# A change to a kernel

A Trainium2 kernel in raw Bass. Each change is traced through the code before it is run; then its result is given, and at the end why.

## The inputs

From the reference program:

~~~python
kernel_name = 'mk_adaln_d1_jaxref_r8_cde214'
_drawn_inputs = setup_inputs
def setup_inputs(seed: int=0):
    np.random.seed(seed)
    _w = jnp.asarray
    def _L0_attn_setup():
        import math
        import jax, jax.numpy as jnp
        import numpy as np
        N_HEADS = 16
        D_EMBED = 128
        key = jax.random.key(seed)
        ks = jax.random.split(key, 5)
        b, l, d = (2, 256, D_EMBED)
        return {'x': jax.random.normal(ks[0], (b, l, d), dtype=jnp.float32), 'w_in': jax.random.normal(ks[1], (3 * d, d), dtype=jnp.float32) * 0.02, 'b_in': jax.random.normal(ks[2], (3 * d,), dtype=jnp.float32) * 0.02, 'w_out': jax.random.normal(ks[3], (d, d), dtype=jnp.float32) * 0.02, 'b_out': jax.random.normal(ks[4], (d,), dtype=jnp.float32) * 0.02}
    _L0_attn_in = _L0_attn_setup()
    def _L0_ffn_setup():
        import jax, jax.numpy as jnp
        import numpy as np
        B, S, D, E, F = (2, 256, 128, 14, 256)
        key = jax.random.key(seed)
        k = jax.random.split(key, 4)
        h = jax.random.normal(k[0], (B, S, D), dtype=jnp.float32)
        router_w = jax.random.normal(k[1], (D, E), dtype=jnp.float32) * 0.02
        w1 = jax.random.uniform(k[2], (E, D, F), dtype=jnp.float32, minval=-1.0, maxval=1.0) * float(np.sqrt(6.0 / D))
        w2 = jax.random.uniform(k[3], (E, F, D), dtype=jnp.float32, minval=-1.0, maxval=1.0) * float(np.sqrt(6.0 / F))
        b1 = jnp.zeros((E, F), dtype=jnp.float32)
        b2 = jnp.zeros((E, D), dtype=jnp.float32)
        return {'h': h, 'router_w': router_w, 'w1': w1, 'b1': b1, 'w2': w2, 'b2': b2}
    _L0_ffn_in = _L0_ffn_setup()
    _L0_c = _w((lambda *s: np.random.randn(*s).astype(np.float32) * 0.05)(32, 128))
    _L0_wmod = _w((lambda *s: np.random.randn(*s).astype(np.float32) * 0.05)(128, 6 * 128) * 128 ** (-0.5))
    _d = {'L0_attn_x': _L0_attn_in['x'], 'L0_attn_w_in': _L0_attn_in['w_in'], 'L0_attn_b_in': _L0_attn_in['b_in'], 'L0_attn_w_out': _L0_attn_in['w_out'], 'L0_attn_b_out': _L0_attn_in['b_out'], 'L0_ffn_router_w': _L0_ffn_in['router_w'], 'L0_ffn_w1': _L0_ffn_in['w1'], 'L0_ffn_b1': _L0_ffn_in['b1'], 'L0_ffn_w2': _L0_ffn_in['w2'], 'L0_ffn_b2': _L0_ffn_in['b2'], 'L0_c': _L0_c, 'L0_wmod': _L0_wmod}
    _x0 = _d['L0_attn_x']
    _d['L0_attn_x'] = jax.random.normal(jax.random.fold_in(jax.random.key(seed), 1), (32, 256, 128), dtype=_x0.dtype)
    del _x0
    return _d
def setup_inputs(seed=0):
    import zlib
    import numpy as np
    out = dict(_drawn_inputs(seed))
    spreads = {'L0_ffn_b1': (0.0, 2.0), 'L0_ffn_b2': (0.0, 2.0)}
    factors = {'L0_attn_w_in': 4.175, 'L0_attn_b_in': 8.0, 'L0_attn_w_out': 4.152, 'L0_attn_b_out': 8.0}
    for name, (base, spread) in spreads.items():
        noise = np.random.default_rng([zlib.crc32(name.encode()), seed]).standard_normal(out[name].shape)
        drawn = base * np.exp(spread * noise) if base else spread * noise
        out[name] = jnp.asarray(drawn.astype(out[name].dtype))
    for name, factor in factors.items():
        out[name] = (out[name] * factor).astype(out[name].dtype)
    return out
~~~

## The kernel

This version passes the check below. Parts that the changes do not touch are left out, as marked.

~~~python
from contextlib import ExitStack
import concourse.bass as bass
from concourse import mybir
from concourse.alu_op_type import AluOpType as ALU
F32 = mybir.dt.float32
BF16 = mybir.dt.bfloat16
I32 = mybir.dt.int32
ACT = mybir.ActivationFunctionType
AX_X = mybir.AxisListType.X
ds = bass.ds
P = 128
D = 128
B = 32
L = 256
LT = L // P
T = B * LT
NTOK = B * L
H = 16
DH = D // H
E = 14
F = 256
FH = F // P
SCALE = float(DH) ** -0.5
EPS = 1e-5
PAIRS = 8
RING = 3
HALF = H // 2
assert PAIRS * 4 == LT * H
Q_PART = [0, 1, 2, 0, 1, 0]
K_PART = [0, 0, 0, 1, 1, 2]
COMBOS = len(Q_PART)
ROWS = 8
ROOM = NTOK + P
PAD_AT = E * ROOM
H2, X2, GW, ID = 0, D, 2 * D, 3 * D
ROW = 3 * D + 1
NO_TOKEN = float(1 << 20)
SLOTS = 16
NT = T + E - 1
TURNS = NT // SLOTS
AT_W1, AT_W2, AT_OUT = 2, 4, 5
BUFS = 4
W1X = F + FH
X_LATE = 12
X_CHUNKS = [(0, 1), (1, 2), (2, 4), (4, 8)] + [(8 + 2 * n, 10 + 2 * n) for n in range(X_LATE)]
MODROWS = 5
MOD_GA, MOD_BIAS, MOD_SCALE, MOD_SHIFT, MOD_GB = range(MODROWS)
def need(eng, sem, value):
    if isinstance(value, int) and value <= 0:
        return
    eng.wait_ge(sem, value)
class Steps:
    def __init__(self, eng, sem, held):
        self.eng, self.sem, self.held, self.n = eng, sem, held, 0
    def then(self, ins):
        self.after(self.did(ins))
    def did(self, ins):
        self.n += 1
        ins.then_inc(self.sem, 1)
        return self.n
    def after(self, n, plain=False):
        self.eng.wait_ge(self.sem, n)
        if plain:
            self.plain()
    def plain(self):
        self.eng.sem_inc(self.held, 1)
class Batch:
    def __init__(self, n):
        self.n = n
    def there(self):
        return 0 <= self.n < B
    def ago(self, j):
        return Batch(self.n - j)
    def slot(self, ring):
        return self.n % ring
    def earlier(self, ring):
        return self.n // ring
    def done(self, ahead=0):
        return min(self.n + 1 + ahead, B)
RING_MOD = 6
PADS_AT = {0: range(0, 5), 1: range(5, 10), 2: range(10, E + 1)}
def over_batches(iteration, drain):
    for k in range(B):
        iteration(Batch(k))
    drain()
def in_range(j):
    return not isinstance(j, int) or 0 <= j < NT
def over_tiles(eng, step, lag):
    for s in range(SLOTS):
        step(s, s, 0)
    with eng.Fori(0, TURNS - 1) as i:
        for s in range(SLOTS):
            step(SLOTS * i + SLOTS + s, s, i + 1)
    for j in range(TURNS * SLOTS, NT + lag):
        step(j, j % SLOTS, j // SLOTS)
def build_adaln_attention_moe(nc, x, w_qkv, b_qk, b_v, w_out, b_out, router_w, w1x, w2, b2, c_t, wmod,
                              ident, before, expert_row, first_row, tile_numbers, token_numbers, out):
    with ExitStack() as ctx:
        def sb(name, shape, dt=F32):
            return ctx.enter_context(nc.sbuf_tensor(name, shape, dt))
        def ps(name, shape, dt=F32):
            return ctx.enter_context(nc.psum_tensor(name, shape, dt))
        def sem(name):
            return ctx.enter_context(nc.semaphore(name))
        def dram(name, shape, dt=F32):
            return nc.dram_tensor(name, shape, dt, kind="Internal").ap()
# ... lines 107 to 116 left out
        w_qk_s = sb("w_qk_s", [P, 2, D])
        b_qk_s = sb("b_qk_s", [P, 2, 2])
# ... lines 119 to 140 left out
        x_s = sb("x_s", [P, T, D])
# ... lines 142 to 146 left out
        mv = sb("mv", [P, 2, LT, 2])
        rstd = sb("rstd", [P, 2, 2 * LT])
        xhat1 = [sb(f"xhat1_{p}", [P, LT, D]) for p in range(2)]
        centred1 = sb("centred1", [P, LT, D])
        xhat2 = sb("xhat2", [P, LT, D])
        h_t = [sb(f"h_t{r}", [P, L]) for r in range(RING_MOD)]
        qk = sb("qk", [P, 2, L])
        rest = sb("rest", [P, 2, L])
        parts = sb("parts", [P, 2, 2, 3, L], BF16)
# ... lines 156 to 169 left out
        first = sb("first", [P, LT, E])
# ... lines 171 to 196 left out
        out_s = [out_room[:, s, :] for s in range(SLOTS)]
        scores = ps("scores", [P, RING, 1024])
        side_a = ps("side_a", [P, 512])
        side_b = ps("side_b", [P, 512])
        xhat_p = side_a[:, 0:L]
        att_p = side_a[:, 0:L]
        v_p = side_a[:, L:2 * L]
        x2_p = side_a[:, 0:L]
        h2_turn = side_b[:, 0:L]
        logit_p = side_b[:, L:L + LT * E]
        rank_p = side_b[:, L + 32:L + 32 + (LT + 1) * E]
        total_p = side_b[:, L + 32 + LT * E:L + 32 + (LT + 1) * E]
        hidden = [scores[:, 0, m * 512:m * 512 + F] for m in range(2)]
        expert_out = [scores[:, 1, m * 512:m * 512 + D] for m in range(2)]
        map_out = [side_a[0:1, n * NT:n * NT + NT] for n in range(2)]
        turned = [scores[:, 2, m * 512:m * 512 + P] for m in range(2)]
        c_loaded = sem("c_loaded")
        wmod_loaded = sem("wmod_loaded")
        w_qk_loaded = sem("w_qk_loaded")
        w_in_loaded = sem("w_in_loaded")
        stacks_set = sem("stacks_set")
        wmod_late_loaded = sem("wmod_late_loaded")
        first_q_ready = sem("first_q_ready")
        first_k_stored = sem("first_k_stored")
        b_qk_turned = sem("b_qk_turned")
        b_taken = sem("b_taken")
        w_moe_loaded = sem("w_moe_loaded")
        x_loaded = [sem(f"x_loaded{n}") for n in range(len(X_CHUNKS))]
        consts_set = sem("consts_set")
        exp_c = sem("exp_c")
        silu_done = sem("silu_done")
        weights_scaled = sem("weights_scaled")
        mod_done = sem("mod_done")
        mod_taken = sem("mod_taken")
        mod_ready = sem("mod_ready")
# ... lines 232 to 241 left out
        rstd_ready = sem("rstd_ready")
        centred = sem("centred")
        xhat1_ready = sem("xhat1_ready")
        xhat1_turned = sem("xhat1_turned")
        h_ready = sem("h_ready")
        q_done = sem("q_done")
        qk_done = sem("qk_done")
        qk_ready = sem("qk_ready")
        parts_ready = sem("parts_ready")
# ... lines 251 to 284 left out
        x_t_ready = sem("x_t_ready")
        w1_ready = sem("w1_ready")
        hid_done = sem("hid_done")
        hid_ready = sem("hid_ready")
        y_done = sem("y_done")
        y_biased = sem("y_biased")
        y_gated = sem("y_gated")
        out_ready = sem("out_ready")
        out_stored = [sem(f"out_stored{s}") for s in range(SLOTS)]
        LOADS_IN = 9
        SETS = 5
        LOADS_STACK = 2 * COMBOS
        LOADS_QK = 3
        LOADS_MOE = 3 * E // 2
        block = ctx.enter_context(nc.Block())
        def load_many(eng, row, at, n, low, high):
            return nc.values_load_multi_w_load_instructions(
                row[0:1, ds(at, n)], (eng.engine,), min_val=low, max_val=high,
                skip_runtime_bounds_check_because="counts and experts are bounded by the shapes")[1]
        def split_by(eng, steps, b):
            eng.wait_ge(qk_ready, b.done())
            need(eng, parts_stored, 16 * b.n - 16)
            if b.n == 2:
                eng.wait_ge(first_k_stored, 16)
            p = b.slot(2)
            steps.plain()
            steps.then(eng.tensor_copy(parts[:, p, :, 0, :], qk[:, :, :]))
            steps.then(eng.tensor_tensor(rest[:, :, :], qk[:, :, :], parts[:, p, :, 0, :], ALU.subtract))
            steps.plain()
            steps.then(eng.tensor_copy(parts[:, p, :, 1, :], rest[:, :, :]))
            eng.tensor_tensor(parts[:, p, :, 2, :], rest[:, :, :], parts[:, p, :, 1, :], ALU.subtract).then_inc(parts_ready, 1)
        def split_first(eng, steps, side, done):
            eng.wait_ge(qk_ready, 1)
            steps.plain()
            steps.then(eng.tensor_copy(parts[:, 0, side, 0, :], qk[:, side, :]))
            steps.then(eng.tensor_tensor(rest[:, side, :], qk[:, side, :], parts[:, 0, side, 0, :], ALU.subtract))
            steps.plain()
            steps.then(eng.tensor_copy(parts[:, 0, side, 1, :], rest[:, side, :]))
            eng.tensor_tensor(parts[:, 0, side, 2, :], rest[:, side, :], parts[:, 0, side, 1, :], ALU.subtract).then_inc(done, 1)
        def load_stacks_by(eng, p, sides):
            for side in sides:
                to, part_of = ((q_stack, Q_PART), (k_stack, K_PART))[side]
                for n, part in enumerate(part_of):
                    src = parts_dram[p, side, part].rearrange("(c g) t -> c (g t)", g=HALF)
                    eng.dma_start(to[p][n:P:ROWS, :, :].rearrange("c g t -> c (g t)"), src).then_inc(stacked[p], 16)
        @block.sync
        def _(sp):
            steps = Steps(sp, sp_held, sp_held)
            sp.dma_start(c_s[:, :], c_t).then_inc(c_loaded, 16)
            def load_x(n):
                t = slice(LT * X_CHUNKS[n][0], LT * X_CHUNKS[n][1])
                sp.dma_start(x_s[:, t, :], x_tiles[:, t, :]).then_inc(x_loaded[n], 16)
            load_x(0)
            sp.dma_start(w_qkv_s[:, :, :], w_qkv).then_inc(w_qk_loaded, 16)
            load_x(1)
            sp.dma_start(w_out_s[:, :], w_out).then_inc(w_in_loaded, 16)
# ... lines 341 to 343 left out
            def store_parts(b):
                p = b.slot(2)
                sp.wait_ge(parts_ready, b.done())
                sp.dma_start(parts_dram[p].rearrange("q s r t -> r (q s) t"),
                             parts[:, p].rearrange("r q s t -> r (q s) t")).then_inc(parts_stored, 16)
                sp.wait_ge(parts_stored, 16 * b.n + 16)
                steps.plain()
            sp.wait_ge(pad_set, 2)
            sp.wait_ge(stacks_set, 4)
            sp.wait_ge(first_q_ready, 1)
            sp.dma_start(parts_dram[0, 0].rearrange("s r t -> r s t"), parts[:, 0, 0]).then_inc(parts_stored, 16)
            sp.wait_ge(parts_stored, 16)
            steps.plain()
            load_stacks_by(sp, 0, (0,))
            load_x(3)
            store_parts(Batch(1))
            sp.wait_ge(mod_ready, 1)
            sp.dma_start(mod_rows, rows_out[:, :, :].rearrange("b r d -> b (r d)")).then_inc(mod_stored, 16)
            load_stacks_by(sp, 1, (0, 1))
            sp.wait_ge(mod_stored, 16)
            def load_late(b):
                if b.n < X_LATE:
                    load_x(len(X_CHUNKS) - X_LATE + b.n)
                k, kind = divmod(b.n - X_LATE, 2)
                if 0 <= k < E // 2:
                    e = slice(2 * k, 2 * k + 2)
                    if kind == 0:
                        sp.dma_start(w1x_s[:, e, :], w1x[:, e, :]).then_inc(w_moe_loaded, 16)
                        sp.dma_start(b2_s[:, e, :], b2[:, 2 * k * D:(2 * k + 2) * D].broadcast_to([P, 2 * D])).then_inc(w_moe_loaded, 16)
                    else:
                        sp.dma_start(w2_s[:, e, :, :], w2[:, e, :, :]).then_inc(w_moe_loaded, 16)
            def pad_front(b):
                for e in PADS_AT.get(b.n, ()):
                    sp.dma_start(table[ROOM * e:ROOM * e + P, :], pad_tile[:, :]).then_inc(pad_stored, 16)
            def iteration(b):
                load_late(b)
                r = b.slot(RING_MOD)
                sp.dma_start(mod_b[r][:, :, :], mod_rows[ds(b.n, 1), :].broadcast_to([P, MODROWS * D])).then_inc(mod_b_loaded[r], 16)
                if b.ago(-2).there():
                    store_parts(b.ago(-2))
                    sp.wait_ge(scored, PAIRS * b.n + PAIRS)
                    load_stacks_by(sp, b.slot(2), (0, 1))
                pad_front(b)
# ... lines 387 to 390 left out
            def load(j, s, turn):
                if s == 0:
                    rows_of_turn[:] = load_many(sp, tile_row, SLOTS * turn, SLOTS, 0, PAD_AT)
                need(sp, out_stored[s], 16 * turn)
                sp.dma_start(rows_in[s][:, :], table[ds(rows_of_turn[s], P), :]).then_inc(rows_loaded[s], 16)
# ... lines 396 to 398 left out
                sp.wait_ge(out_stored[s], 16 * len(range(s, NT, SLOTS)))
        @block.gpsimd
        def _(pool):
            steps = Steps(pool, pool_steps, pool_held)
            pool.memset(ones_s[:, :], 1.0).then_inc(consts_set, 1)
            pool.memset(minus_half[:, :], -0.5).then_inc(consts_set, 1)
            pool.memset(eps_s[:, :], EPS).then_inc(consts_set, 1)
            pool.memset(one_hot[:, :, :], 0.0).then_inc(consts_set, 1)
            pool.memset(batch_s[:, :], L).then_inc(consts_set, 1)
            pool.memset(pad_tile[:, 0:ID], 0.0).then_inc(pad_set, 1)
            pool.memset(pad_tile[:, ID:ROW].bitcast(I32), int(NO_TOKEN)).then_inc(pad_set, 1)
            for stack in (q_stack[1], k_stack[1]):
                pool.memset(stack[:, :, :], 0.0).then_inc(stacks_set, 1)
            pool.wait_ge(consts_set, SETS)
            def mod_row(b, r):
                return mod_b[b.slot(RING_MOD)][:, r:r + 1, :].broadcast_to([P, LT, D])
            def root(count):
                pool.wait_ge(stats, count)
                var = mv[:, :, :, 1:2].rearrange("p k t o -> p (k t o)")
                steps.then(pool.tensor_tensor(rstd[:, 0, :], var, eps_s[:, :], ALU.add))
                pool.tensor_tensor(rstd[:, 1, :], rstd[:, 0, :], minus_half[:, :], ALU.pow).then_inc(rstd_ready, 1)
            def normalise_x(b):
                x_b = x_s[:, ds(LT * b.n, LT), :]
                pool.tensor_tensor(centred1[:, :, :], x_b, mv[:, 0, :, 0:1].broadcast_to([P, LT, D]), ALU.subtract).then_inc(centred, 1)
                pool.wait_ge(rstd_ready, b.n + 1)
                pool.wait_ge(centred, b.done())
                root_of = rstd[:, 1, 0:LT].rearrange("p (t o) -> p t o", o=1).broadcast_to([P, LT, D])
                pool.tensor_tensor(xhat1[b.slot(2)][:, :, :], centred1[:, :, :], root_of, ALU.mult).then_inc(xhat1_ready, 1)
            def attention_rows(b):
                pool.wait_ge(inverted, b.done())
                need(pool, att_turned, b.n)
                def each_head(v):
                    return v.rearrange("p (n o) -> p n o", o=1).broadcast_to([P, LT * H, DH])
                pool.tensor_tensor(att[:, :, :].rearrange("p t (h d) -> p (t h) d", d=DH), each_head(exp_sum[:, b.slot(2), :]),
                                   each_head(inverse[:, :]), ALU.mult).then_inc(att_ready, 1)
            def gate(b):
                pool.wait_ge(mod_b_loaded[b.slot(RING_MOD)], 16 * b.earlier(RING_MOD) + 16)
                need(pool, projected, b.n)
                pool.tensor_tensor(w_gated[:, :], w_out_s[:, :], mod_b[b.slot(RING_MOD)][:, MOD_GA, :], ALU.mult).then_inc(gated, 1)
            def add_bias(b):
                x_b = x_s[:, ds(LT * b.n, LT), :]
                pool.tensor_tensor(x_b, x_b, mod_row(b, MOD_BIAS), ALU.add).then_inc(biased, 1)
            def modulate2(b):
                pool.wait_ge(xhat2_ready, b.done())
                steps.then(pool.tensor_tensor(h_scaled[:, :, :], xhat2[:, :, :], mod_row(b, MOD_SCALE), ALU.mult))
                pool.tensor_tensor(rows[b.slot(3)][:, :, H2:H2 + D], h_scaled[:, :, :], mod_row(b, MOD_SHIFT),
                                   ALU.add).then_inc(h2_ready, 1)
            def scatter(b):
                pool.wait_ge(weighed, b.done())
                r = b.slot(3)
                pool.tensor_tensor(rows[r][:, :, ID:ROW].bitcast(I32), token_id[:, :].rearrange("p (t o) -> p t o", o=1),
                                   batch_s[:, :].rearrange("p (t o) -> p t o", o=1), ALU.add)
                steps.then(pool.tensor_tensor(token_id[:, :], token_id[:, :], batch_s[:, :], ALU.add))
                pool.tensor_tensor(rows[r][:, :, GW:GW + D], mod_row(b, MOD_GB),
                                   weight[:, 1, :].rearrange("p (t o) -> p t o", o=1).broadcast_to([P, LT, D]),
                                   ALU.mult).then_inc(weighted, 1)
                if b.n == 0:
                    pool.wait_ge(pad_stored, 16 * (E + 1))
                pool.wait_ge(placed, b.done())
                pool.wait_ge(weighted, b.done())
                steps.plain()
                for t in range(LT):
                    pool.indirect_dma_start(table, bass.IndirectOffsetOnAxis(ap=place_i[r][:, t:t + 1], axis=0),
                                            rows[r][:, t, :], None).then_inc(scattered[r], 16)
            for n in range(2):
                root(n + 1)
                normalise_x(Batch(n))
            split_first(pool, steps, 1, parts_ready)
            root(3)
            normalise_x(Batch(2))
            split_by(pool, steps, Batch(1))
            pool.wait_ge(w_in_loaded, 16 * LOADS_IN)
            def iteration(b):
                root(b.n + 4)
                if b.ago(1).there():
                    attention_rows(b.ago(1))
                if b.ago(2).there():
                    modulate2(b.ago(2))
                if b.ago(1).there():
                    gate(b.ago(1))
# ... lines 479 to 486 left out
            def drain():
                last = Batch(B - 1)
                root(B + 4)
                modulate2(last.ago(1))
                attention_rows(last)
                gate(last)
                add_bias(last)
                scatter(last.ago(2))
                root(B + 5)
                scatter(last.ago(1))
                scatter(last)
            over_batches(iteration, drain)
            def store(j, s, turn):
                pool.wait_ge(out_ready, j + 1)
                steps.plain()
                pool.indirect_dma_start(out_rows, bass.IndirectOffsetOnAxis(ap=rows_in[s][:, ID:ROW].bitcast(I32), axis=0),
                                        out_s[s][:, :], None, bounds_check=NTOK - 1, oob_is_err=False).then_inc(out_stored[s], 16)
            over_tiles(pool, store, 0)
        @block.scalar
        def _(act):
            act.dma_start(wmod_s[:, 0:2 * D], wmod[:, 0:2 * D]).then_inc(wmod_loaded, 16)
            act.dma_start(ident_s[:, :], ident).then_inc(w_qk_loaded, 16)
            act.wait_ge(c_loaded, 16)
            act.activation(silu_s[:, 0, :], c_s[:, :], ACT.Exp, scale=-1.0).then_inc(exp_c, 1)
            act.dma_start(b_qk_s[:, 0, :], b_qk).then_inc(w_qk_loaded, 16)
            act.dma_start(wmod_s[:, 2 * D:6 * D], wmod[:, 2 * D:6 * D]).then_inc(wmod_late_loaded, 16)
            def exp_pair(b, i):
                act.wait_ge(maxed, PAIRS * b.n + i + 1)
                p, buf = b.slot(2), scores[:, (PAIRS * b.n + i) % RING, :]
                t, g = i // 4, i % 4 * 2
                for k in range(4):
                    n = t * H + k // 2 * HALF + g + k % 2
                    last = act.activation(buf[:, k * L:k * L + L], buf[:, k * L:k * L + L], ACT.Exp,
                                          bias=neg_max[:, p, n:n + 1], accum_out=exp_sum[:, p, n:n + 1])
                last.then_inc(exped, 1)
            def take_att(b):
                act.wait_ge(att_turned, b.done())
                need(act, opt_t_ready, b.n)
                act.copy(att_t[:, :], att_p).then_inc(att_t_ready, 1)
            def router_exp(b):
                act.wait_ge(below_ready, b.done())
                act.activation(exp_l[:, :, :], below[:, :, :], ACT.Exp).then_inc(expl_ready, 1)
            def iteration(b):
                for i in range(PAIRS):
                    exp_pair(b, i)
                    if i == 0 and b.ago(3).there():
                        router_exp(b.ago(3))
                    if i == 4 and b.ago(1).there():
                        take_att(b.ago(1))
            def drain():
                last = Batch(B - 1)
                router_exp(last.ago(2))
                take_att(last)
                router_exp(last.ago(1))
                router_exp(last)
                act.wait_ge(expl_ready, B)
                act.activation(gelu_first[:, :], exp_l[:, 0, 0:2], ACT.Gelu)
            act.dma_start(b_v_s[:, :], b_v.rearrange("o d -> d o")).then_inc(w_in_loaded, 16)
            act.dma_start(before_f[:, :], before).then_inc(w_in_loaded, 16)
            act.dma_start(expert_s[:, :, :], expert_row.broadcast_to([P, 3 * E])).then_inc(w_in_loaded, 16)
            act.dma_start(tile_no[:, :], tile_numbers).then_inc(w_in_loaded, 16)
            act.dma_start(token_id[:, :], token_numbers).then_inc(w_in_loaded, 16)
            act.dma_start(next_row[:, :], first_row.broadcast_to([P, E])).then_inc(w_in_loaded, 16)
            act.wait_ge(stacks_set, 4)
            act.wait_ge(parts_ready, 1)
            act.dma_start(parts_dram[0, 1].rearrange("s r t -> r s t"), parts[:, 0, 1]).then_inc(first_k_stored, 16)
            act.wait_ge(first_k_stored, 16)
            load_stacks_by(act, 0, (1,))
            over_batches(iteration, drain)
            def gelu(j, s, turn):
                if in_range(j):
                    act.wait_ge(x_turned, j + 1)
                    need(act, hid_done, j - BUFS + 1)
                    act.copy(x_t[:, s % BUFS, :], turned[s % 2]).then_inc(x_t_ready, 1)
                if in_range(j - AT_W1):
                    n, k = j - AT_W1, (s - AT_W1) % SLOTS
# ... lines 563 to 570 left out
        def _(pe):
# ... lines 572 to 576 left out
            last.then_inc(mod_done, 1)
            def late_mod():
                pe.wait_ge(wmod_late_loaded, 16)
                for n in range(2):
                    last = pe.matmul(scores[0:B, 0, n * 512:n * 512 + 3 * D], silu, wmod_s[:, n * 3 * D:(n + 1) * 3 * D], start=True, stop=True)
                last.then_inc(mod_done, 1)
            def turn_x(b):
                pe.wait_ge(xhat1_ready, b.done())
                need(pe, h_ready, b.n)
                need(pe, x2_ready, b.n - 3)
                for t in range(LT):
                    last = pe.transpose(xhat_p[:, t * P:t * P + P], xhat1[b.slot(2)][:, t, :], ident_s[:, :])
                last.then_inc(xhat1_turned, 1)
            def project_q(b):
                pe.wait_ge(h_ready, b.done())
                need(pe, qk_ready, b.n)
                need(pe, counted, b.n - 4)
                pe.matmul(side_b[:, 0:L], w_qk_s[:, 0, :], h_t[b.slot(RING_MOD)][:, :], start=True, stop=True)
            def project_k(b):
                pe.matmul(side_b[:, L:2 * L], w_qk_s[:, 1, :], h_t[b.slot(RING_MOD)][:, :], start=True, stop=True).then_inc(qk_done, 1)
            def score(b, i):
                p, c = b.slot(2), (PAIRS * b.n + i) % RING
                if i == 0:
                    pe.wait_ge(stacked[p], 16 * LOADS_STACK * b.earlier(2) + 16 * LOADS_STACK)
                need(pe, exped, PAIRS * b.n + i - RING + 1)
                t, g = i // 4, i % 4 * 2
                for j in range(2):
                    for e in range(2):
                        r = slice(64 * e, 64 * e + 64)
                        at = e * 512 + j * L
                        last = pe.matmul(scores[:, c, at:at + L], q_stack[p][r, g + j, t * P:t * P + P],
                                         k_stack[p][r, g + j, :], start=True, stop=True)
                last.then_inc(scored, 1)
            def turn_att(b):
                pe.wait_ge(att_ready, b.done())
                pe.wait_ge(h_ready, b.done(3))
                if not b.ago(-3).there():
                    need(pe, x2_ready, b.n)
                for t in range(LT):
                    last = pe.transpose(att_p[:, t * P:t * P + P], att[:, t, :], ident_s[:, :])
                last.then_inc(att_turned, 1)
            def project_v(b):
                pe.wait_ge(att_t_ready, b.done())
                pe.matmul(v_p, w_qkv_s[:, 2, :], h_t[b.slot(RING_MOD)][:, :], start=True, stop=True).then_inc(v_done, 1)
            def project_out(b):
                pe.wait_ge(opt_t_ready, b.done())
                pe.wait_ge(gated, b.done())
                for t in range(LT):
                    last = pe.matmul(x2_p[:, t * P:t * P + P], opt_t[:, t * P:t * P + P], w_gated[:, :], start=True, stop=True)
                last.then_inc(projected, 1)
            def turn_h2(b):
                pe.wait_ge(h2_ready, b.done())
                pe.wait_ge(qk_ready, b.done(4))
                if not b.ago(-4).there():
                    need(pe, counted, b.n)
                for t in range(LT):
                    last = pe.transpose(h2_turn[:, t * P:t * P + P], rows[b.slot(3)][:, t, H2:H2 + D], ident_s[:, :])
                last.then_inc(h2_turned, 1)
            def route(b):
                pe.wait_ge(h2_t_ready, b.done())
                for t in range(LT):
                    last = pe.matmul(logit_p[:, t * E:t * E + E], h2_t[:, t * P:t * P + P], router_s[:, :], start=True, stop=True)
                last.then_inc(logits_done, 1)
            def rank(b):
                pe.wait_ge(hot_ready, b.done())
                hot = one_hot[:, :, :].rearrange("p t e -> p (t e)")
                pe.matmul(rank_p, before_s[:, :], hot, start=True, stop=False, skip_group_check=True)
                pe.matmul(rank_p[:, E:3 * E], ones_s[:, :], hot[:, 0:2 * E], start=False, stop=False, skip_group_check=True)
                pe.matmul(total_p, ones_s[:, :], hot[:, 0:E], start=False, stop=True, skip_group_check=True).then_inc(ranked, 1)
            pe.wait_ge(weights_scaled, 3)
            pe.matmul(scores[:, 2, 0:2], ident_qk[:, :], b_qk_s[:, 0, :], start=True, stop=True).then_inc(b_qk_turned, 1)
            for n in range(2):
                turn_x(Batch(n))
                project_q(Batch(n))
                project_k(Batch(n))
                if n == 0:
                    late_mod()
            pe.wait_ge(b_taken, 1)
            pe.wait_ge(mod_taken, 2)
            pe.wait_ge(w_in_loaded, 16 * LOADS_IN)
            def iteration(b):
                score(b, 0)
                if b.ago(2).there():
                    project_out(b.ago(2))
                score(b, 1)
                if b.ago(3).there():
                    rank(b.ago(3))
                score(b, 2)
                if b.ago(-2).there():
# ... lines 666 to 730 left out
        def _(dve):
            steps = Steps(dve, dve_steps, dve_held)
            dve.memset(mv[:, :, :, :], 1.0)
            for stack in (q_stack[0], k_stack[0]):
                dve.memset(stack[:, :, :], 0.0).then_inc(stacks_set, 1)
            dve.wait_ge(exp_c, 1)
            steps.then(dve.tensor_scalar(silu_s[:, 0, :], silu_s[:, 0, :], 1.0, None, ALU.add))
            steps.then(dve.reciprocal(silu_s[:, 1, :], silu_s[:, 0, :]))
            dve.tensor_tensor(silu_s[:, 2, :], c_s[:, :], silu_s[:, 1, :], ALU.mult).then_inc(silu_done, 1)
            step = {}
            def sums_of_rows(src, bn, key):
                for t in range(LT):
                    last = dve.bn_stats(bn[:, t, :], src(t))
                step[key] = steps.did(last)
            def x_row(b, t):
                return x_s[:, ds(LT * b.n + t, 1), :].rearrange("p t d -> p (t d)")
            def x2_row(b, t):
                return rows[b.slot(3)][:, t, X2:X2 + D]
            def stats_x(b):
                for n, chunk in enumerate(X_CHUNKS):
                    if b.n == chunk[0]:
                        dve.wait_ge(x_loaded[n], 16)
                sums_of_rows(lambda t: x_row(b, t), bn1, "x")
            def stats_x2(b):
                dve.wait_ge(x2_ready, b.done())
                steps.plain()
                sums_of_rows(lambda t: x2_row(b, t), bn2, "rows")
            def means(of_x, of_rows, taken=0):
                if of_x:
                    need(dve, xhat1_ready, taken)
                    steps.after(step["x"], plain=True)
                    for t in range(LT):
                        last = dve.bn_aggr(mv[:, 0, t, :], bn1[:, t, :])
                if of_rows:
                    steps.after(step["rows"], plain=True)
                    for t in range(LT):
                        last = dve.bn_aggr(mv[:, 1, t, :], bn2[:, t, :])
                last.then_inc(stats, 1)
            def normalise_x2(b, count):
                dve.wait_ge(rstd_ready, count)
                need(dve, h2_ready, b.n)
                for t in range(LT):
                    last = dve.tensor_scalar(xhat2[:, t, :], x2_row(b, t), mv[:, 1, t, 0:1], rstd[:, 1, LT + t:LT + t + 1],
                                             ALU.subtract, ALU.mult)
                last.then_inc(xhat2_ready, 1)
            def own_h2(b, count):
                dve.wait_ge(h2_ready, b.n)
                for t in range(LT):
                    step["scaled"] = steps.did(dve.scalar_tensor_tensor(
                        out=h_scaled[:, t, :], in0=x2_row(b, t), scalar=mv[:, 1, t, 0:1], in1=mod_b[b.slot(RING_MOD)][:, MOD_SCALE, :],
                        op0=ALU.subtract, op1=ALU.mult))
                dve.wait_ge(rstd_ready, count)
                steps.after(step["scaled"])
                for t in range(LT):
# ... lines 785 to 788 left out
            def make_h(b):
                dve.wait_ge(xhat1_turned, b.done())
                dve.tensor_scalar(h_t[b.slot(RING_MOD)][:, :], xhat_p, scale_a[:, ds(b.n, 1)], shift_a[:, ds(b.n, 1)],
                                  ALU.mult, ALU.add).then_inc(h_ready, 1)
            def take_qk(b):
                dve.wait_ge(qk_done, b.done())
                need(dve, parts_ready, b.n)
                dve.tensor_tensor(qk[:, :, :], side_b[:, :].rearrange("p (s t) -> p s t", s=2),
                                  b_qk_s[:, 1, :].rearrange("p (s o) -> p s o", o=1).broadcast_to([P, 2, L]), ALU.add).then_inc(qk_ready, 1)
            def row_max(b, i):
                dve.wait_ge(scored, PAIRS * b.n + i + 1)
                t, g = i // 4, i % 4 * 2
                to = neg_max[:, b.slot(2), t * H:t * H + H].rearrange("p (e g) -> p e g", e=2)[:, :, g:g + 2]
                dve.tensor_reduce(to, scores[:, (PAIRS * b.n + i) % RING, :].rearrange("p (e j m) -> p e j m", e=2, j=2),
                                  AX_X, ALU.max, negate=True).then_inc(maxed, 1)
            def invert_sums(b):
                dve.wait_ge(exped, PAIRS * b.n + PAIRS)
                need(dve, att_ready, b.n)
                dve.reciprocal(inverse[:, :], exp_sum[:, b.slot(2), :]).then_inc(inverted, 1)
            def weigh_values(b):
                dve.wait_ge(v_done, b.done())
                dve.scalar_tensor_tensor(out=opt_t[:, :], in0=v_p, scalar=b_v_s[:, 0:1], in1=att_t[:, :],
                                         op0=ALU.add, op1=ALU.mult).then_inc(opt_t_ready, 1)
            def take_h2(b):
                dve.wait_ge(h2_turned, b.done())
                need(dve, logits_done, b.n)
                dve.tensor_copy(h2_t[:, :], h2_turn).then_inc(h2_t_ready, 1)
            def residual(b):
                dve.wait_ge(projected, b.done())
                dve.wait_ge(biased, b.done())
                r = b.slot(3)
                need(dve, scattered[r], 16 * LT * b.earlier(3))
                dve.tensor_tensor(rows[r][:, :, X2:X2 + D], x2_p.rearrange("p (t d) -> p t d", t=LT),
                                  x_s[:, ds(LT * b.n, LT), :], ALU.add).then_inc(x2_ready, 1)
            def bcast(v):
                return v.rearrange("p (t o) -> p t o", o=1).broadcast_to([P, LT, E])
            def per_tile(v):
                return v.rearrange("p (o e) -> p o e", o=1).broadcast_to([P, LT, E])
            logits = logit_p.rearrange("p (t e) -> p t e", t=LT)
            def highest(b):
                dve.wait_ge(logits_done, b.done())
                step["top"] = steps.did(dve.tensor_reduce(top[:, :], logits, AX_X, ALU.max))
            def compare(b):
                steps.after(step["top"])
                dve.tensor_tensor(below[:, :, :], logits, bcast(top[:, :]), ALU.subtract).then_inc(below_ready, 1)
            def candidates(b):
                dve.wait_ge(below_ready, b.done())
                step["first"] = steps.did(dve.scalar_tensor_tensor(out=first[:, :, :], in0=below[:, :, :], scalar=0.0,
                                                    in1=per_tile(expert_s[:, 0, :]), op0=ALU.is_ge, op1=ALU.mult))
            def choose(b):
                steps.after(step["first"])
                step["rank"] = steps.did(dve.tensor_reduce(rank_top[:, :], first[:, :, :], AX_X, ALU.max))
            def mark(b):
                steps.after(step["rank"])
                dve.tensor_tensor(one_hot[:, 0:LT, :], first[:, :, :], bcast(rank_top[:, :]), ALU.is_equal).then_inc(hot_ready, 1)
            def find_place(b):
                dve.wait_ge(ranked, b.done())
                step["place"] = steps.did(dve.tensor_tensor(place[:, 0], rank_p[:, 0:LT * E].rearrange("p (t e) -> p t e", t=LT),
                                                            per_tile(next_row[:, :]), ALU.add))
            def own_place(b):
                steps.after(step["place"])
                dve.tensor_tensor(next_row[:, :], next_row[:, :], total_p, ALU.add).then_inc(counted, 1)
                step["own"] = steps.did(dve.tensor_tensor(place[:, 1], place[:, 0], one_hot[:, 0:LT, :], ALU.mult))
            def note_place(b):
                steps.after(step["own"])
                dve.tensor_reduce(place_i[b.slot(3)][:, :], place[:, 1], AX_X, ALU.max).then_inc(placed, 1)
            def weigh(b):
                dve.wait_ge(expl_ready, b.done())
                step["weight"] = steps.did(dve.tensor_reduce(weight[:, 0, :], exp_l[:, :, :], AX_X, ALU.add))
            def invert_weight(b):
                steps.after(step["weight"])
                need(dve, weighted, b.n)
                dve.reciprocal(weight[:, 1, :], weight[:, 0, :]).then_inc(weighed, 1)
            stats_x(Batch(0))
            means(True, False)
            dve.wait_ge(w_qk_loaded, 16 * LOADS_QK)
            dve.tensor_copy(ident_qk[:, :].rearrange("p (e d g) -> p e d g", e=2, d=DH),
                            ident_s[:, :].rearrange("p (e g d) -> p e d g", e=2, g=HALF)).then_inc(weights_scaled, 1)
            for n in range(2):
                dve.tensor_scalar(w_qk_s[:, n, :].rearrange("p (e d g) -> p e d g", e=2, d=DH),
                                  w_qkv_s[:, n, :].rearrange("p (e g d) -> p e d g", e=2, g=HALF),
                                  (SCALE, 1.0)[n], None, ALU.mult).then_inc(weights_scaled, 1)
            dve.wait_ge(mod_done, 1)
            dve.tensor_copy(shift_a[:, :], scores[:, 1, 0:B])
            steps.then(dve.tensor_scalar(scale_a[:, :], scores[:, 1, 512:512 + B], 1.0, None, ALU.add))
            make_h(Batch(0))
            dve.wait_ge(b_qk_turned, 1)
            steps.plain()
            dve.tensor_scalar(b_qk_s[:, 1, 0:1], scores[:, 2, 0:1], SCALE, None, ALU.mult)
            steps.then(dve.tensor_copy(b_qk_s[:, 1, 1:2], scores[:, 2, 1:2]))
            dve.sem_inc(b_taken, 1)
            stats_x(Batch(1))
            dve.wait_ge(xhat1_ready, 1)
            steps.plain()
            means(True, False)
            take_qk(Batch(0))
            split_first(dve, steps, 0, first_q_ready)
            make_h(Batch(1))
            stats_x(Batch(2))
            dve.wait_ge(xhat1_ready, 2)
            steps.plain()
            means(True, False)
            dve.wait_ge(consts_set, SETS)
            def take_mod():
                dve.wait_ge(mod_done, 2)
                for n in range(2):
                    dve.tensor_copy(mod_s[:, n * 3 * D:(n + 1) * 3 * D], scores[0:B, 0, n * 512:n * 512 + 3 * D]).then_inc(mod_taken, 1)
            def modulate():
                dve.wait_ge(mod_taken, 2)
# ... lines 898 to 912 left out
            modulate()
            dve.wait_ge(xhat1_ready, 3)
            steps.plain()
            dve.tensor_copy(before_s[:, :], before_f[:, :])
            dve.tensor_scalar(next_row[:, :], next_row[:, :], float(P), None, ALU.add)
            def prepare_map():
                e_row = expert_s[0:NT, 1, :]
                of_e = e_row.rearrange("p (e o) -> p e o", o=1).broadcast_to([NT, E, E])
                than_e = e_row.rearrange("p (o e) -> p o e", o=1).broadcast_to([NT, E, E])
                dve.tensor_tensor(below_it[:, :, :], of_e, than_e, ALU.is_gt)
                dve.memset(sums_of[:, 0, :], 1.0)
                steps.then(dve.tensor_copy(sums_of[:, 1, :], e_row))
                for v in (expert_now, expert_late, tile_row):
                    steps.then(dve.memset(v[:, :], 0))
# ... lines 927 to 1040 left out
            dve.scalar_tensor_tensor(out=map_f[:, 4:5], in0=map_f[:, 0:1], scalar=tile_no[:, 0:1], in1=map_f[:, 2:3],
                                     op0=ALU.mult, op1=ALU.add).then_inc(map_set, 1)
            dve.wait_ge(map_turned, 1)
            dve.tensor_copy(expert_now[:, 0:NT], map_out[0])
            dve.tensor_copy(expert_late[:, AT_W2:NT + AT_W2], map_out[0])
            dve.tensor_scalar(tile_row[:, 0:NT], map_out[1], float(PAD_AT), None, ALU.add).then_inc(map_ready, 1)
            dve.wait_ge(map_ready, 1)
            dve.wait_ge(w_moe_loaded, 16 * LOADS_MOE)
            now, late = [], []
            def tile(j, s, turn):
# ... lines 1051 to 1054 left out
                if in_range(n):
                    dve.wait_ge(y_done, n + 1)
                    dve.tensor_tensor(y_biased_s[:, k % 2, :], expert_out[k % 2],
                                      b2_s[:, ds(late[s], 1), :].rearrange("p o d -> p (o d)"), ALU.add).then_inc(y_biased, 1)
                if in_range(j):
                    need(dve, hid_ready, j - BUFS + 1)
                    dve.tensor_copy(w1_e[:, s % BUFS, :], w1x_s[:, ds(now[s], 1), :].rearrange("p o f -> p (o f)")).then_inc(w1_ready, 1)
                if in_range(n):
                    dve.wait_ge(y_biased, n + 1)
                    dve.tensor_tensor(y_gated_s[:, k % 2, :], y_biased_s[:, k % 2, :], rows_in[k][:, GW:GW + D],
                                      ALU.mult).then_inc(y_gated, 1)
                n, k = j - AT_OUT, (s - AT_OUT) % SLOTS
                if in_range(n):
                    dve.wait_ge(y_gated, n + 1)
                    dve.tensor_tensor(out_s[k][:, :], y_gated_s[:, k % 2, :], rows_in[k][:, X2:X2 + D], ALU.add).then_inc(out_ready, 1)
            over_tiles(dve, tile, AT_OUT)
def _laid_out(inp):
# ... lines 1072 to 1098 left out
def kernel(**inputs):
# ... lines 1100 to 1105 left out
    for name, a in arrays.items():
        feeds[f"in_{name}_dram"] = a
        args.append(nc.dram_tensor(f"in_{name}_dram", a.shape, mybir.dt.from_np(a.dtype), kind="ExternalInput").ap())
    args.append(nc.dram_tensor("out_0_dram", (B, L, D), F32, kind="ExternalOutput").ap())
# ... lines 1110 to 1113 left out
~~~

## The check

Each version is built for the chip and then run in the instruction-level simulator with its race detector on. The run must end, and the outputs must be finite and agree with the reference within bounds. A version can fail by a data race, a semaphore race, a deadlock, NaN or inf, wrong values, a read of memory that it has not written, or a refusal by the build. The simulator fills memory that was never written with NaN and refuses most reads of bytes that still belong to an earlier tile. The race detector takes semaphore waits and drains, with what follows from them, as order. Queue order serves between TensorE's matmuls and transposes, except in the row-tile case below; on another engine it does not order a compute instruction's write after an earlier compute instruction's read, whatever the distance. It also counts as data races, when nothing orders them, two engines on one PSUM bank and 32-partition quadrant, reads included; two matmuls from different row tiles of one tiling mode into one bank and quadrant; and two Pool instructions in which different Q7 cores both read or both write the same 16 partitions, the cores being counted from each operand's start partition. A wait on an engine's compute instruction covers its earlier compute instructions. Most reads of SBUF or PSUM bytes last written under another tensor's name are refused, padding included.

## Change 1, to the kernel above

~~~diff
--- before.py
+++ after.py
@@ -216,6 +216,11 @@
         w_in_loaded = sem("w_in_loaded")
         stacks_set = sem("stacks_set")
         wmod_late_loaded = sem("wmod_late_loaded")
+        b_qk_loaded = sem("b_qk_loaded")
+        first_q_done = sem("first_q_done")
+        first_high = sem("first_high")
+        first_rest = sem("first_rest")
+        first_middle = sem("first_middle")
         first_q_ready = sem("first_q_ready")
         first_k_stored = sem("first_k_stored")
         b_qk_turned = sem("b_qk_turned")
@@ -294,7 +299,7 @@
         LOADS_IN = 9
         SETS = 5
         LOADS_STACK = 2 * COMBOS
-        LOADS_QK = 3
+        LOADS_QK = 2
         LOADS_MOE = 3 * E // 2
         block = ctx.enter_context(nc.Block())
         def load_many(eng, row, at, n, low, high):
@@ -313,14 +318,6 @@
             steps.plain()
             steps.then(eng.tensor_copy(parts[:, p, :, 1, :], rest[:, :, :]))
             eng.tensor_tensor(parts[:, p, :, 2, :], rest[:, :, :], parts[:, p, :, 1, :], ALU.subtract).then_inc(parts_ready, 1)
-        def split_first(eng, steps, side, done):
-            eng.wait_ge(qk_ready, 1)
-            steps.plain()
-            steps.then(eng.tensor_copy(parts[:, 0, side, 0, :], qk[:, side, :]))
-            steps.then(eng.tensor_tensor(rest[:, side, :], qk[:, side, :], parts[:, 0, side, 0, :], ALU.subtract))
-            steps.plain()
-            steps.then(eng.tensor_copy(parts[:, 0, side, 1, :], rest[:, side, :]))
-            eng.tensor_tensor(parts[:, 0, side, 2, :], rest[:, side, :], parts[:, 0, side, 1, :], ALU.subtract).then_inc(done, 1)
         def load_stacks_by(eng, p, sides):
             for side in sides:
                 to, part_of = ((q_stack, Q_PART), (k_stack, K_PART))[side]
@@ -355,11 +352,11 @@
             sp.wait_ge(parts_stored, 16)
             steps.plain()
             load_stacks_by(sp, 0, (0,))
-            load_x(3)
             store_parts(Batch(1))
             sp.wait_ge(mod_ready, 1)
             sp.dma_start(mod_rows, rows_out[:, :, :].rearrange("b r d -> b (r d)")).then_inc(mod_stored, 16)
             load_stacks_by(sp, 1, (0, 1))
+            load_x(3)
             sp.wait_ge(mod_stored, 16)
             def load_late(b):
                 if b.n < X_LATE:
@@ -408,7 +405,7 @@
             pool.memset(pad_tile[:, 0:ID], 0.0).then_inc(pad_set, 1)
             pool.memset(pad_tile[:, ID:ROW].bitcast(I32), int(NO_TOKEN)).then_inc(pad_set, 1)
             for stack in (q_stack[1], k_stack[1]):
-                pool.memset(stack[:, :, :], 0.0).then_inc(stacks_set, 1)
+                pool.memset(stack[:, :, :].bitcast(F32), 0.0).then_inc(stacks_set, 1)
             pool.wait_ge(consts_set, SETS)
             def mod_row(b, r):
                 return mod_b[b.slot(RING_MOD)][:, r:r + 1, :].broadcast_to([P, LT, D])
@@ -460,10 +457,9 @@
                 for t in range(LT):
                     pool.indirect_dma_start(table, bass.IndirectOffsetOnAxis(ap=place_i[r][:, t:t + 1], axis=0),
                                             rows[r][:, t, :], None).then_inc(scattered[r], 16)
-            for n in range(2):
-                root(n + 1)
-                normalise_x(Batch(n))
-            split_first(pool, steps, 1, parts_ready)
+            root(1)
+            root(2)
+            normalise_x(Batch(1))
             root(3)
             normalise_x(Batch(2))
             split_by(pool, steps, Batch(1))
@@ -508,7 +504,7 @@
             act.dma_start(ident_s[:, :], ident).then_inc(w_qk_loaded, 16)
             act.wait_ge(c_loaded, 16)
             act.activation(silu_s[:, 0, :], c_s[:, :], ACT.Exp, scale=-1.0).then_inc(exp_c, 1)
-            act.dma_start(b_qk_s[:, 0, :], b_qk).then_inc(w_qk_loaded, 16)
+            act.dma_start(b_qk_s[:, 0, :], b_qk).then_inc(b_qk_loaded, 16)
             act.dma_start(wmod_s[:, 2 * D:6 * D], wmod[:, 2 * D:6 * D]).then_inc(wmod_late_loaded, 16)
             def exp_pair(b, i):
                 act.wait_ge(maxed, PAIRS * b.n + i + 1)
@@ -547,6 +543,16 @@
             act.dma_start(tile_no[:, :], tile_numbers).then_inc(w_in_loaded, 16)
             act.dma_start(token_id[:, :], token_numbers).then_inc(w_in_loaded, 16)
             act.dma_start(next_row[:, :], first_row.broadcast_to([P, E])).then_inc(w_in_loaded, 16)
+            first = [parts[:, 0, side, :, :] for side in range(2)]
+            act.wait_ge(b_taken, 1)
+            act.wait_ge(first_q_done, 1)
+            act.activation(first[0][:, 0, :], side_b[:, 0:L], ACT.Identity, bias=b_qk_s[:, 1, 0:1]).then_inc(first_high, 1)
+            act.wait_ge(qk_done, 1)
+            act.activation(first[1][:, 0, :], side_b[:, L:2 * L], ACT.Identity, bias=b_qk_s[:, 1, 1:2]).then_inc(first_high, 1)
+            act.wait_ge(first_rest, 1)
+            act.copy(first[0][:, 1, :], rest[:, 0, :]).then_inc(first_middle, 1)
+            act.wait_ge(qk_ready, 1)
+            act.copy(first[1][:, 1, :], rest[:, 1, :]).then_inc(first_middle, 1)
             act.wait_ge(stacks_set, 4)
             act.wait_ge(parts_ready, 1)
             act.dma_start(parts_dram[0, 1].rearrange("s r t -> r s t"), parts[:, 0, 1]).then_inc(first_k_stored, 16)
@@ -591,7 +597,9 @@
                 pe.wait_ge(h_ready, b.done())
                 need(pe, qk_ready, b.n)
                 need(pe, counted, b.n - 4)
-                pe.matmul(side_b[:, 0:L], w_qk_s[:, 0, :], h_t[b.slot(RING_MOD)][:, :], start=True, stop=True)
+                last = pe.matmul(side_b[:, 0:L], w_qk_s[:, 0, :], h_t[b.slot(RING_MOD)][:, :], start=True, stop=True)
+                if b.n == 0:
+                    last.then_inc(first_q_done, 1)
             def project_k(b):
                 pe.matmul(side_b[:, L:2 * L], w_qk_s[:, 1, :], h_t[b.slot(RING_MOD)][:, :], start=True, stop=True).then_inc(qk_done, 1)
             def score(b, i):
@@ -644,6 +652,7 @@
                 pe.matmul(rank_p[:, E:3 * E], ones_s[:, :], hot[:, 0:2 * E], start=False, stop=False, skip_group_check=True)
                 pe.matmul(total_p, ones_s[:, :], hot[:, 0:E], start=False, stop=True, skip_group_check=True).then_inc(ranked, 1)
             pe.wait_ge(weights_scaled, 3)
+            pe.wait_ge(b_qk_loaded, 16)
             pe.matmul(scores[:, 2, 0:2], ident_qk[:, :], b_qk_s[:, 0, :], start=True, stop=True).then_inc(b_qk_turned, 1)
             for n in range(2):
                 turn_x(Batch(n))
@@ -871,18 +880,27 @@
             dve.wait_ge(mod_done, 1)
             dve.tensor_copy(shift_a[:, :], scores[:, 1, 0:B])
             steps.then(dve.tensor_scalar(scale_a[:, :], scores[:, 1, 512:512 + B], 1.0, None, ALU.add))
+            dve.wait_ge(rstd_ready, 1)
+            for t, done in enumerate((centred, xhat1_ready)):
+                dve.tensor_scalar(xhat1[0][:, t, :], x_s[:, t, :], mv[:, 0, t, 0:1], rstd[:, 1, t:t + 1],
+                                  ALU.subtract, ALU.mult).then_inc(done, 1)
+            stats_x(Batch(1))
+            dve.wait_ge(xhat1_ready, 1)
+            steps.plain()
+            means(True, False)
             make_h(Batch(0))
             dve.wait_ge(b_qk_turned, 1)
             steps.plain()
             dve.tensor_scalar(b_qk_s[:, 1, 0:1], scores[:, 2, 0:1], SCALE, None, ALU.mult)
-            steps.then(dve.tensor_copy(b_qk_s[:, 1, 1:2], scores[:, 2, 1:2]))
-            dve.sem_inc(b_taken, 1)
-            stats_x(Batch(1))
-            dve.wait_ge(xhat1_ready, 1)
-            steps.plain()
-            means(True, False)
-            take_qk(Batch(0))
-            split_first(dve, steps, 0, first_q_ready)
+            dve.tensor_copy(b_qk_s[:, 1, 1:2], scores[:, 2, 1:2]).then_inc(b_taken, 1)
+            dve.wait_ge(b_taken, 1)
+            for side, done in enumerate((first_rest, qk_ready)):
+                dve.wait_ge(first_high, side + 1)
+                dve.scalar_tensor_tensor(out=rest[:, side, :], in0=side_b[:, side * L:side * L + L], scalar=b_qk_s[:, 1, side:side + 1],
+                                         in1=parts[:, 0, side, 0, :], op0=ALU.add, op1=ALU.subtract).then_inc(done, 1)
+            for side, done in enumerate((first_q_ready, parts_ready)):
+                dve.wait_ge(first_middle, side + 1)
+                dve.tensor_tensor(parts[:, 0, side, 2, :], rest[:, side, :], parts[:, 0, side, 1, :], ALU.subtract).then_inc(done, 1)
             make_h(Batch(1))
             stats_x(Batch(2))
             dve.wait_ge(xhat1_ready, 2)
~~~

### Trace

1. The hunks in order.
- New semaphores: `b_qk_loaded`, `first_q_done`, `first_high`, `first_rest`, `first_middle`.
- `LOADS_QK` goes from 3 to 2, which sets the wait on `w_qk_loaded`.
- `split_first` is removed; it touched `qk`, `rest` and `parts[:, 0]`.
- SP: `load_x(3)` moves behind `load_stacks_by(sp, 1, (0, 1))`.
- Pool: the memsets of `q_stack[1]` and `k_stack[1]` go through `.bitcast(F32)`.
- Pool: `normalise_x(Batch(0))` and the k-side split are dropped.
- ACT: the `b_qk` load increments `b_qk_loaded`.
- ACT: two Identity activations read `side_b` into `parts`, and two copies read `rest` into `parts`.
- PE: the q matmul of batch 0 increments `first_q_done`.
- PE: `pe.wait_ge(b_qk_loaded, 16)` stands before the bias matmul.
- DVE: normalises batch 0 itself, moves `stats_x(Batch(1))` earlier, and computes `rest` and part 2 of `parts[:, 0]`.

2. Does `w_qk_loaded` still add up? Two DMAs remain on it, `w_qkv_s` from SP and `ident_s` from ACT, giving 32. The DVE waits `16 * LOADS_QK` = 32, the full count. The single reader of `b_qk_s[:, 0, :]` is the bias matmul, now behind `b_qk_loaded` at 16. Both counts match.

3. Can the later `load_x(3)` block anything? Chunk 3 covers batches 4 to 7, and `stats_x` waits on `x_loaded[3]` at `b.n == 4`. SP reaches the load after `parts_ready` 2 and `mod_ready` 1. The first needs `qk_ready` 2 from `take_qk(Batch(1))`, whose call lies in the left-out lines after `modulate`; those lines are not judged. The printed prologue uses batches 0 to 2 only.

4. The bitcast memset writes zeros over the same tensors under the same names, with the same two increments of `stacks_set`. The declarations of the stacks are left out, so their alignment cannot be added up here.

5. Batch 0 normalisation on the DVE. `dve.wait_ge(rstd_ready, 1)` orders the read of `rstd[:, 1, t:t + 1]` after `root(1)`. `root(1)` waited on `stats` 1, so `mv[:, 0]` from the first `bn_aggr` pair is also ordered. `x_s[:, 0:2]` was waited for in `stats_x(Batch(0))`. Tile 0 increments `centred` to 1 and tile 1 increments `xhat1_ready` to 1. Can `root(2)` overwrite `rstd` too early? It waits on `stats` 2, which follows `dve.wait_ge(xhat1_ready, 1)` and the second `means`. That same wait orders the new `bn_aggr` writes of `mv` after the reads. In `normalise_x(Batch(1))` the Pool raises `centred` to 2 and waits for `b.done()` = 2; the DVE increment precedes it through `stats` 2. `turn_x(Batch(0))` waits `xhat1_ready` 1, which covers both tiles. This hunk is ordered throughout.

6. Which bank is `side_b`? It is `ps("side_b", [P, 512])` in fp32: 512 × 4 = 2048 bytes per partition. `scores` takes 3 × 1024 × 4 = 12288 bytes, six banks; `side_a` and `side_b` take one each, eight in all. So `side_b[:, 0:L]` (bytes 0 to 1023) and `side_b[:, L:2 * L]` (bytes 1024 to 2047) share one bank, on all 128 partitions and all four quadrants. The Trainium skill, PSUM — Partial Sum Buffer, states that two engines on one bank and quadrant at once collide even at disjoint columns, and that a ScalarE read beside a VectorE read counts as well.

7. First pair on that bank: the PE k matmul and the first ACT activation. For n = 0 the PE issues
`last = pe.matmul(side_b[:, 0:L], ...)` with `last.then_inc(first_q_done, 1)`, then at once `project_k`: `pe.matmul(side_b[:, L:2 * L], ...).then_inc(qk_done, 1)`.
`project_k` holds no wait. ACT runs
`act.wait_ge(b_taken, 1)`, `act.wait_ge(first_q_done, 1)`, then `act.activation(first[0][:, 0, :], side_b[:, 0:L], ...)`.
Does either wait cover the k matmul? `first_q_done` covers the q matmul and earlier PE work only. `b_taken` comes from the DVE copy behind `b_qk_turned` 1 and `make_h(Batch(0))` (`xhat1_turned` 1); both increments come from PE instructions issued before `project_q`. Earlier ACT waits are `c_loaded` alone. `act.wait_ge(qk_done, 1)` stands after this activation, not before. In the other direction, the PE waits for nothing from ACT between the two matmuls. The PE write of `side_b[:, 256:512]` and the ACT read of `side_b[:, 0:256]` are therefore unordered on one bank, and both are released by the end of the same q matmul.

8. Second pair: DVE side 0 and ACT side 1. The DVE runs `dve.wait_ge(first_high, 1)` and reads `side_b[:, 0:256]` in `scalar_tensor_tensor`. ACT meanwhile passes `qk_done` 1 and reads `side_b[:, 256:512]`. `act.wait_ge(first_rest, 1)` comes only after that second activation, and the DVE waits for `first_high` 2 only on side 1. These two reads by different engines of one bank have no order. The DVE side-0 read is not ordered with the k matmul either, since `first_high` 1 does not follow `qk_done`. The removed `take_qk(Batch(0))` carried `dve.wait_ge(qk_done, 1)` and was the sole reader of the bank.

9. The remaining new accesses. DVE side 1 waits `first_high` 2, which follows `qk_done` 1 and both ACT reads. `project_q(Batch(1))` waits `qk_ready` 1, now raised by that DVE instruction, so the next write of `side_b` follows all four reads. `b_qk_s[:, 1, :]` is written before `b_taken`, on which both ACT and DVE wait. `rest[:, 0]` reaches ACT through `first_rest` 1 and `rest[:, 1]` through `qk_ready` 1; part 1 returns through `first_middle` 1 and 2. `parts_ready` 1 comes from the DVE on side 1, `first_q_ready` on side 0, and the two stores wait on them. The Pool's `split_by(Batch(1))` rewrites `rest` after `qk_ready` 2; `take_qk(Batch(1))` carries `need(dve, parts_ready, 1)`, which orders the earlier reads of `rest`.

10. Cycles and operands. ACT needs `b_taken` and `first_q_done`; these rest on `exp_c`, the ACT loads issued earlier, `h_ready` 1 and `weights_scaled` 3, none of which needs the new ACT block. No cycle forms. Each new DVE instruction has at most one PSUM tensor input, and the ACT writes of bf16 go to SBUF. The name `first` is rebound locally inside the ACT function, so the DVE's `first` tensor is untouched. The values are q plus scaled bias, split in three bf16 parts, with `rest` equal to the fp32 sum minus part 0.

11. Weighing. Counts, values and waits on SBUF close in steps 2, 5 and 9, and no deadlock is in the printed lines. Step 7 shows an unordered PE write and ACT read on the bank of `side_b`, missing on every schedule and met in the prologue of batch 0. Step 8 shows an unordered ACT read and DVE read on the same bank just after it. The forecast is a data race, a PSUM bank conflict on `side_b`, first between the `project_k` matmul and the first Identity activation.

Verdict before the run: it fails with a data race (chance of passing: 3 in 100).

### Result

The version failed with a data race.

~~~text
PsumBankConflict: PSUM bank conflict (core 0): Activation READ(side_b) and the earlier PE WRITE(side_b) both use PSUM bank 7, partitions 0-31, and nothing orders them: the earlier instruction is PE instruction #7 and engine Activation is only synchronized with PE instructions through #6.
Prior Instruction I-4605 :  PE Matmult out=[dt.float32@side_b_set+256:[[512, 128], [1, 256]]] in=[dt.float32@h_t0_set:[[256, 128], [1, 256]], dt.float32@w_qk_s_set+128:[[256, 128], [1, 128]]] start_tensor_calc=True stop_tensor_calc=True tile_size=(128, 128) tile_position=(0, 0)  update:S[qk_done]++1
Current Instruction I-2773 : ACT Activation wait:S[first_q_done]>=1 out=[dt.bfloat16@parts_set:[[3072, 128], [1, 256]]] in=[dt.float32@side_b_set:[[512, 128], [1, 256]], dt.float32@b_qk_s_set+2:[[4, 128], [1, 1]], 1, 0] func=ActivationFunctionType.Identity  update:S[first_high]++1
~~~

## Trying a fix

Step 7 found it: PE instruction #7 is the `project_k` write of `side_b`, and ACT is synchronized only through #6, the q matmul. Step 8 names the second pair. The repair tried here puts the ACT reads behind `qk_done`, and the DVE reads behind both ACT reads.

~~~diff
--- before.py
+++ after.py
@@ -547,6 +547,6 @@
             act.wait_ge(b_taken, 1)
             act.wait_ge(first_q_done, 1)
+            act.wait_ge(qk_done, 1)
             act.activation(first[0][:, 0, :], side_b[:, 0:L], ACT.Identity, bias=b_qk_s[:, 1, 0:1]).then_inc(first_high, 1)
-            act.wait_ge(qk_done, 1)
             act.activation(first[1][:, 0, :], side_b[:, L:2 * L], ACT.Identity, bias=b_qk_s[:, 1, 1:2]).then_inc(first_high, 1)
             act.wait_ge(first_rest, 1)
@@ -896,5 +896,5 @@
             dve.wait_ge(b_taken, 1)
             for side, done in enumerate((first_rest, qk_ready)):
-                dve.wait_ge(first_high, side + 1)
+                dve.wait_ge(first_high, 2)
                 dve.scalar_tensor_tensor(out=rest[:, side, :], in0=side_b[:, side * L:side * L + L], scalar=b_qk_s[:, 1, side:side + 1],
                                          in1=parts[:, 0, side, 0, :], op0=ALU.add, op1=ALU.subtract).then_inc(done, 1)
~~~

The bank of `side_b` now passes from both PE matmuls to both ACT reads, then to both DVE reads, then through `qk_ready` 1 to `project_q(Batch(1))`. No cycle arises: `project_k` waits for nothing from ACT, and neither activation needs the DVE after `b_taken`. The second `qk_done` increment follows `qk_ready` 1, hence the ACT wait. What remains is a fault in left-out lines or in the untested prologue that the first one hid. Chance of passing: 87 in 100.

The patched version passed the check.

The run confirms that the moved wait on `qk_done` and the raised wait on `first_high` leave no conflict and no deadlock in the simulator; the patched version was not run on a chip. The patch cures both pairs. It gives up overlaps, among them the first activation beside the k matmul, and DVE side 0 beside ACT side 1. `first_q_done` now adds no order. An ACT wait on `first_rest` before its second activation would have ordered the second pair too.

## Why change 1 failed

The rule: two engines must not use one bank and quadrant unordered, even at disjoint columns. The check reports it, and the Trainium skill, PSUM — Partial Sum Buffer, gives for trn2 status 1004 and mostly wrong data for a colliding reader. A chip would be harmed when the accesses overlap (not run on a chip). Before the change, `take_qk` opened with `dve.wait_ge(qk_done, b.done())`, which covered both matmuls.

The trace in hindsight. Steps 6 and 7 decide the case: they gave the bank and the reported pair. Step 7's words that the end of the q matmul releases both accesses are wrong: the k matmul has no wait and only follows in PE queue order, and the ACT read needs `b_taken` as well. Neither orders the two accesses. Step 8's pair is not in the message, which holds one conflict only; it stands by the code, and the wait for `first_high` 2 removes it. Step 8 called `take_qk(Batch(0))` the sole reader of the bank, which holds only for the projections of batch 0: `take_h2`, `highest` and `find_place`, among others, read `side_b` later. Step 3 rested on the left-out call of `take_qk(Batch(1))`, as did step 9's ordering of `rest`, and step 4 on the left-out declarations of the stacks. The patched version keeps the late `load_x(3)` and the `.bitcast(F32)` memsets, so both build and finish in the simulator.

To carry over. When a change gives one half of a PSUM tensor its own completion semaphore so that a reader starts early, work out the bank of each half in bytes. If the halves share a 2 KiB bank and quadrant, check that every matmul into that bank is ordered either before or after each read, and that reads by ScalarE and VectorE are ordered with each other.
